# A change to a kernel

A Trainium2 kernel in raw Bass. Each change is traced through the code before it is run; then its result is given, and at the end why.

## The inputs

From the reference program:

~~~python
kernel_name = 'mk_cond_seq_d1_seqx_r4_90f3f4'
~~~

The reference program's inputs, by name, type and shape:

~~~text
x: float32 [8, 256, 256]
cond_1024: float32 [8, 256]
mask_BxS_bf1: bool [8, 256]
L0_cond_wq: float32 [256, 256]
L0_cond_bq: float32 [256]
L0_cond_wk: float32 [256, 256]
L0_cond_bk: float32 [256]
L0_cond_wv: float32 [256, 256]
L0_cond_bv: float32 [256]
L0_cond_wo: float32 [256, 256]
L0_cond_bo: float32 [256]
L0_cond_ln1_g: float32 [256]
L0_cond_ln1_b: float32 [256]
L0_cond_ada1_w: float32 [256, 512]
L0_cond_ada1_b: float32 [512]
L0_cond_ln2_g: float32 [256]
L0_cond_ln2_b: float32 [256]
L0_cond_ada2_w: float32 [256, 512]
L0_cond_ada2_b: float32 [512]
L0_cond_ff_w1: float32 [256, 1024]
L0_cond_ff_b1: float32 [1024]
L0_cond_ff_w2: float32 [1024, 256]
L0_cond_ff_b2: float32 [256]
~~~

## The kernel

This version passes the check below. Parts that the changes do not touch are left out, as marked.

~~~python
from contextlib import ExitStack
import concourse.bass as bass
from concourse import mybir
ALU = mybir.AluOpType
ACT = mybir.ActivationFunctionType
F32 = mybir.dt.float32
F32R = mybir.dt.float32r
U8 = mybir.dt.uint8
AX_X = mybir.AxisListType.X
P = 128
B, S, H, NH = 8, 256, 256, 16
HD = H // NH
ROT = HD // 2
FF = 4 * H
CC = H // P
TT = S // P
FC = FF // P
EPS = 1e-5
SCALE = float(HD) ** -0.5
MASKED = 1e30
G4 = 4
CHUNKS = 2 * NH // 2
SLOTS = 2 * NH // G4
HALF = NH // 2
ROW_MASK = 3 * HD
ROWS_A = ROW_MASK + 1
ROW_MAX = ROWS_A
ROWS_B = ROW_MAX + 2
W_QK, W_V = 0, CC * 2 * H
W_O = W_V + CC * H
W_1 = W_O + CC * H
W_2 = W_1 + CC * FF
W_ALL = W_2 + FC * H
W_CHUNK = 1024
VECS = {}
# ... lines 36 to 40 left out
N_VEC = _at
PARTS = ((0, 0), (1, 0), (0, 1))
def block_kernel(nc, x_d, condT_d, mask_row_d, mask_col_d, weights_d, ada_d, vecs_d, rope_d,
                 bo_d, bff2_d, ident_d, out_d):
    ctx = ExitStack()
    with ctx:
        def sb(name, shape, dt=F32):
            return ctx.enter_context(nc.sbuf_tensor(name, shape, dt))
        def ps(name, shape):
            return ctx.enter_context(nc.psum_tensor(name, shape, F32))
        def sem(name):
            return ctx.enter_context(nc.semaphore(name))
        x_sb = sb("x_sb", [P, B * TT, H])
# ... lines 54 to 57 left out
        ident = sb("ident", [P, P])
# ... lines 59 to 81 left out
        v_all = sb("v_all", [P, 4, TT, H])
# ... lines 83 to 89 left out
        xn = rows_n
# ... lines 91 to 94 left out
        ps_sc = ps("ps_sc", [P, 3, 2, S])
# ... lines 96 to 98 left out
        scratch = nc.dram_tensor("scratch", [2, 2, 2, 2, P, S], F32, kind="Internal").ap()
        mask_dram = nc.dram_tensor("mask_dram", [B, S], F32, kind="Internal").ap()
        BT = 4
        NBLK = B * TT // BT
        TB = BT * P
        h2s = qs[:, :, :, :].rearrange("p a h s -> p (a h s)").rearrange(
            "p (t l c n) -> p t l c n", t=NBLK, l=2, c=CC)
        mlp_room = ks[:, :, :, :].rearrange("p a h s -> p (a h s)")
        gs = mlp_room[:, 0:2 * 2 * TB].rearrange("p (f l n) -> p f l n", f=2, l=2)
        h2_32 = rcos[:, :, :].rearrange("p a s -> p (a s)").rearrange("p (c n) -> p c n", c=CC)
        g32 = rsin[:, :, :].rearrange("p a s -> p (a s)").rearrange("p (f n) -> p f n", f=2)
        y_sb = qk32[:, :, :]
        ps_t = ps_max
        ps_f = ps_sc[:, 0:2, :, :].rearrange("p f a s -> p f (a s)")
        ps_y = ps_m2[:, :, :].rearrange("p a (i c) -> p (a i) c", i=2)
        cond_in, x_in, small_in, ada_in = sem("cond_in"), sem("x_in"), sem("small_in"), sem("ada_in")
        w_in, w_hi, w_split = sem("w_in"), sem("w_hi"), sem("w_split")
        w_first_in, w_first_hi, w_first = sem("w_first_in"), sem("w_first_hi"), sem("w_first")
        stacks_set, v_ones_set, half_set = sem("stacks_set"), sem("v_ones_set"), sem("half_set")
        mask_ready, mask_out, mod_ready, mod_added, aff_half, aff_ready = (
            sem("mask_ready"), sem("mask_out"), sem("mod_ready"), sem("mod_added"), sem("aff_half"), sem("aff_ready"))
        norm_step, xn_ready, xn_turned, h_copied, h_hi, h_lo = (
            sem("norm_step"), sem("xn_ready"), sem("xn_turned"), sem("h_copied"), sem("h_hi"), sem("h_lo"))
        bo_added = sem("bo_added")
        qk_ready, qk_copied, v_ready, v_copied, v_ones_ready = (
            sem("qk_ready"), sem("qk_copied"), sem("v_ready"), sem("v_copied"), sem("v_ones_ready"))
        cos_done, sin_done, even_rotated, odd_rotated, qk_hi, qk_lo, qk_lo_odd = (
            sem("cos_done"), sem("sin_done"), sem("even_rotated"), sem("odd_rotated"), sem("qk_hi"), sem("qk_lo"),
            sem("qk_lo_odd"))
# ... lines 128 to 130 left out
        max_scores, max_taken, max_hi, max_lo, max_turned, max_copied = (
            sem("max_scores"), sem("max_taken"), sem("max_hi"), sem("max_lo"), sem("max_turned"), sem("max_copied"))
        scores_ready, exp_done, pv_done, o_copied, o_turned = (
            sem("scores_ready"), sem("exp_done"), sem("pv_done"), sem("o_copied"), sem("o_turned"))
        den_done, o_normed, on_turned, a_copied, a_hi, a_lo, attn_ready, attn_added = (
            sem("den_done"), sem("o_normed"), sem("on_turned"), sem("a_copied"), sem("a_hi"), sem("a_lo"),
            sem("attn_ready"), sem("attn_added"))
        var_ready, rstd_ready, n2_step, xn2_ready, xn2_turned, h2_copied, h2_hi, h2_lo, bff2_added = (
            sem("var_ready"), sem("rstd_ready"), sem("n2_step"), sem("xn2_ready"), sem("xn2_turned"), sem("h2_copied"), sem("h2_hi"), sem("h2_lo"),
            sem("bff2_added"))
        f_ready, g_done, g_hi, g_lo, ff2_done, y_added, out_written = (
            sem("f_ready"), sem("g_done"), sem("g_hi"), sem("g_lo"), sem("ff2_done"), sem("y_added"),
            sem("out_written"))
        def wait(eng, s, value):
            if not isinstance(value, int) or value > 0:
                eng.wait_ge(s, value)
        def lead(eng, *counts):
            for count in counts:
                if not isinstance(count, int):
                    eng.compute_val(count)
            eng.wait_ge(stacks_set, 1)
        def has(seq):
            return not isinstance(seq, int) or 0 <= seq < B
        def at(j, *which):
            return isinstance(j, int) and j in which
        def steps(eng, step):
            for j in range(-3, 1):
                step(j, j % 2)
            with eng.Fori(0, (B - 4) // 2) as i:
                step(2 * i + 1, 1)
                step(2 * i + 2, 0)
            for j in range(B - 3, B + 1):
                step(j, j % 2)
        def vec(name, k=0):
            col = VECS[name][0] + k
            return vecs[:, col:col + 1]
        EARLY = 100
        MISC = [
            (0, "max1", 0, max_copied, 2, 2),
            (1, "o1", -1, o_normed, 2, 2),
            (EARLY + 2, "xn", 3, h_copied, 1, 1),
            (2, "on", -1, a_copied, 1, 1),
            (EARLY + 4, "qk_even", 3, qk_copied, 2, 1),
            (4, "max0", 1, max_copied, 2, 1),
            (EARLY + 5, "qk_odd", 3, qk_copied, 2, 2),
            (5, "o0", 0, o_normed, 2, 1),
            (EARLY + 6, "proj_o", -1, attn_added, 1, 1),
            (EARLY + 7, "v", 3, v_copied, 1, 1),
        ]
        BANK = {name: n % 2 for n, (_, name, *_) in enumerate(MISC)}
        def wait_bank(pe, j, index):
# ... lines 182 to 193 left out
        def _(sp):
# ... lines 195 to 216 left out
            def load_max(par, turned, half):
                lead(sp, turned)
                sp.wait_ge(max_copied, turned)
                for l in range(2):
                    sp.dma_start(qs[ROW_MAX + l:ROW_MAX + l + 1, par, half * HALF:(half + 1) * HALF, :]
                                 .bitcast(F32),
                                 mT[l * HALF:(l + 1) * HALF, half, :].bitcast(F32)
                                 ).then_inc(maxrow_in[half], 16)
            def step(j, par):
                if has(j):
                    load_max(par, 2 * j + 2, 1)
                if has(j + 1):
                    if has(j - 1):
                        lead(sp, CHUNKS * j)
                        sp.wait_ge(scores_ready, CHUNKS * j)
                    else:
                        sp.wait_ge(stacks_set, 1)
                        sp.wait_ge(mask_out, 16)
                        sp.wait_ge(scratch_written, 16 * (j + 2))
                    load_stack(1 - par, mask_dram[bass.ds(j + 1, 1), :], 1)
                if has(j + 2):
                    lead(sp, j + 3)
                    sp.wait_ge(qk_lo_odd, j + 3)
                    sp.wait_ge(qk_lo, j + 3)
                    sp.wait_ge(qk_hi, j + 3)
                    if has(j):
                        lead(sp, 80 * (j + 1))
                        sp.wait_ge(stack_in[0], 80 * (j + 1))
                        sp.wait_ge(stack_in[1], 80 * (j + 1))
                    sp.dma_start(scratch[par].rearrange("k l e p s -> p (k l e) s"),
                                 parts[:, :, :, :, :].rearrange("p k l e s -> p (k l e) s").bitcast(F32)
                                 ).then_inc(scratch_written, 16)
                    lead(sp, 16 * (j + 3))
                    sp.wait_ge(scratch_written, 16 * (j + 3))
                    if has(j):
                        lead(sp, CHUNKS * j + CHUNKS // 2)
                        sp.wait_ge(scores_ready, CHUNKS * j + CHUNKS // 2)
                    else:
                        sp.wait_ge(stacks_set, 1)
                        sp.wait_ge(mask_out, 16)
                    load_stack(par, mask_dram[bass.ds(j + 2, 1), :], 0)
                if has(j + 1):
                    load_max(1 - par, 2 * j + 3, 0)
            steps(sp, step)
            for t in range(NBLK):
                sp.wait_ge(y_added, t + 1)
                sp.dma_start(out_d[2 * t:2 * t + 2].rearrange("b (t p) c -> p (b t) c", p=P),
                             y_sb).then_inc(out_written, 16)
            sp.wait_ge(out_written, 16 * NBLK)
        @block.gpsimd
        def _(pool):
            pool.memset(qs[0:64, :, :, :].bitcast(F32), 1.0)
            pool.memset(ks[0:64, :, :, :].bitcast(F32), -1.0).then_inc(stacks_set, 1)
            pool.memset(v_ones[:], 0.0).then_inc(v_ones_set, 1)
            pool.memset(minus_half[:], -0.5).then_inc(half_set, 1)
            def split_weights(n):
# ... lines 273 to 276 left out
                pool.tensor_tensor(wts[:, 1, cols], stage[:], wts[:, 0, cols].bitcast(F32),
                                   ALU.subtract).then_inc(w_split, 1)
            def inverse_deviation(n, count):
                pool.wait_ge(var_ready, count)
                pool.tensor_tensor(rstd[:, 0:n], var_eps[:, 0:n], minus_half[:, 0:n],
                                   ALU.pow).then_inc(rstd_ready, 1)
            def step(j, par):
                if has(j + 3):
                    if at(j, -3):
                        pool.wait_ge(half_set, 1)
                    else:
                        pool.wait_ge(xn_ready, j + 3)
                    inverse_deviation(TT, j + 4)
                if has(j + 2):
                    pool.wait_ge(qk_hi, j + 3)
                    pool.tensor_tensor(parts[:, :, 1, 1, :], rcos[:, 2:4, :],
                                       parts[:, :, 0, 1, :].bitcast(F32), ALU.subtract).then_inc(qk_lo_odd, 1)
                if has(j + 3):
                    pool.wait_ge(xn_ready, j + 4)
                    if at(j, -3):
                        pool.wait_ge(small_in, 16 * 7)
                    rows = x_sb[:, bass.ds((j + 3) * TT, TT), :]
                    pool.tensor_tensor(rows, rows, bo_bc[:].unsqueeze(1).to_broadcast([P, TT, H]),
                                       ALU.add).then_inc(bo_added, 1)
                if at(j, -3, -2, -1, 0):
                    split_weights(2 + j + 3)
                if has(j + 3):
                    pool.wait_ge(qk_copied, 2 * (j + 4))
                    wait(pool, even_rotated, j + 3)
                    pool.tensor_tensor(rsin[:], qk32[:],
                                       rope[:, 1:2, :].to_broadcast([P, 4, S]),
                                       ALU.mult).then_inc(sin_done, 1)
                    pool.wait_ge(sin_done, j + 4)
                    pool.wait_ge(cos_done, j + 4)
                    pool.tensor_tensor(rcos[:, 2:4, :], rcos[:, 2:4, :], rsin[:, 0:2, :],
                                       ALU.add).then_inc(odd_rotated, 1)
                if has(j + 1):
                    if at(j, -1):
                        pool.wait_ge(v_ones_set, 1)
                    pool.wait_ge(mask_ready, 2)
                    pool.wait_ge(v_copied, j + 2)
                    wait(pool, pv_done, SLOTS * j)
                    seq = v_all[:, bass.ds((j + 1) % 4, 1), :, :].rearrange("p a t c -> p (a t) c")
                    pool.tensor_copy(v_ones[:, 1 - par, :, :, 0:HD],
                                     seq.rearrange("p t (h d) -> p t h d", d=HD))
                    m = mask_col[:, bass.ds((j + 1) * TT, TT)]
                    pool.tensor_copy(v_ones[:, 1 - par, :, :, HD:HD + 1],
                                     m.unsqueeze(2).unsqueeze(3).to_broadcast([P, TT, NH, 1])
                                     ).then_inc(v_ones_ready, 1)
            steps(pool, step)
            for t in range(NBLK):
                inverse_deviation(BT, B + t + 1)
                pool.wait_ge(xn2_ready, t + 1)
                rows = x_sb[:, t * BT:(t + 1) * BT, :]
                pool.tensor_tensor(rows, rows, bff2_bc[:].unsqueeze(1).to_broadcast([P, BT, H]),
                                   ALU.add).then_inc(bff2_added, 1)
        @block.scalar
        def _(act):
            act.dma_start(x_sb[:, 0:TT, :], x_d[0].rearrange("(t p) c -> p t c", p=P)).then_inc(x_in, 16)
            act.dma_start(stage[:], weights_d[:, 0:W_CHUNK]).then_inc(w_first_in, 16)
            act.dma_start(qk32[:, :, :].rearrange("p a s -> p (a s)"),
                          weights_d[:, W_CHUNK:2 * W_CHUNK]).then_inc(w_first_in, 16)
            def copy_max(seq, half):
                act.wait_ge(max_turned, 2 * seq + half + 1)
                wait(act, maxrow_in[half], 32 * seq)
                act.activation(mT[:, half, :], ps_m2[0:2 * HALF, BANK[f"max{half}"], 0:S], ACT.Copy).then_inc(max_copied, 1)
            def load_weights(n):
                if n == 2:
                    act.wait_ge(w_first, 2)
                else:
                    act.wait_ge(w_split, n - 2)
                act.dma_start(stage[:], weights_d[:, n * W_CHUNK:(n + 1) * W_CHUNK]).then_inc(w_in, 16)
            def copy_out(seq, g):
                act.wait_ge(pv_done, SLOTS * seq + 2 * g + 2)
                wait(act, o_turned, 2 * seq + g // 2)
                act.activation(oT[:, g, :], ps_o[:, 0:S], ACT.Copy).then_inc(o_copied, 1)
            def step(j, par):
                if at(j, -3, -2, -1, 0):
                    load_weights(2 + j + 3)
                for s in range(SLOTS):
                    if has(j):
                        wait(act, pv_done, SLOTS * j + s - 1)
                        for c in (2 * s, 2 * s + 1):
                            act.wait_ge(scores_ready, CHUNKS * j + c + 1)
                            at_head = 2 * (c % 2)
                            act.activation(pT[:, s % 2, at_head:at_head + 2, :], ps_sc[:, c % 3, :, :],
                                           ACT.Exp, scale=SCALE).then_inc(exp_done, 1)
                    if s == 0 and has(j - 1):
                        copy_out(j - 1, 3)
                    if s in (2, 4, 6) and has(j):
                        copy_out(j, s // 2 - 1)
                    if s == 0 and has(j):
                        copy_max(j, 1)
                    if s == 1 and has(j + 2):
                        act.wait_ge(even_rotated, j + 3)
                        act.wait_ge(odd_rotated, j + 3)
                        wait(act, scratch_written, 16 * (j + 2))
                        act.activation(parts[:, :, 0, :, :].rearrange("p k e s -> p e k s"),
                                       rcos[:, :, :].rearrange("p (e k) s -> p e k s", e=2),
                                       ACT.Copy).then_inc(qk_hi, 1)
                    if s == 3 and has(j - 1):
                        act.wait_ge(on_turned, j + 1)
                        wait(act, a_lo, j)
                        for c in range(CC):
                            op = act.activation(aT32[:, c, :], ps_m2[:, BANK["on"], c * S:(c + 1) * S], ACT.Identity,
                                                bias=vec("bv", c))
                        op.then_inc(a_copied, 1)
                        act.wait_ge(a_copied, j)
                        wait(act, attn_ready, j)
                        act.activation(a_s[:, 0, :, :], aT32[:], ACT.Copy).then_inc(a_hi, 1)
                    if s == 2 and has(j + 3):
                        act.wait_ge(xn_turned, j + 4)
                        if at(j, -3):
                            act.wait_ge(aff_ready, 2)
# ... lines 391 to 403 left out
                    if s in (4, 5) and has(j + 3):
# ... lines 405 to 408 left out
                        for k in range(2):
                            op = act.activation(qk32[:, 2 * e + k, :], ps_m2[:, BANK[("qk_even", "qk_odd")[e]], k * S:(k + 1) * S],
                                                ACT.Identity, bias=vec("bqk", 2 * e + k))
                        op.then_inc(qk_copied, 1)
                    if s == 7 and has(j + 3):
                        act.wait_ge(v_ready, j + 4)
                        wait(act, v_ones_ready, j)
                        if at(j, -3):
                            act.wait_ge(mask_ready, 2)
                        for t in range(TT):
                            op = act.activation(
                                v_all[:, bass.ds((j + 3) % 4, 1), t, :].rearrange("p a c -> p (a c)"),
                                ps_m2[:, BANK["v"], t * H:(t + 1) * H], ACT.Copy,
                                scale=mask_col[:, bass.ds((j + 3) * TT + t, 1)])
                        op.then_inc(v_copied, 1)
            steps(act, step)
            def copy_norm2(t):
                act.wait_ge(xn2_turned, t + 1)
                wait(act, h2_lo, t)
                for c in range(CC):
                    for b in range(2):
                        op = act.activation(h2_32[:, c, b * S:(b + 1) * S],
                                            ps_t[:, c, b * S:(b + 1) * S], ACT.Identity,
                                            scale=aff[:, 1, 0, c, bass.ds(2 * t + b, 1)],
                                            bias=aff[:, 1, 1, c, bass.ds(2 * t + b, 1)])
                op.then_inc(h2_copied, 1)
            copy_norm2(0)
            for t in range(NBLK):
                for f in range(FC):
                    act.wait_ge(f_ready, t * FC + f + 1)
                    wait(act, g_lo, t * FC + f - 1)
                    act.activation(g32[:, f % 2, :], ps_f[:, f % 2, :], ACT.Gelu,
                                   bias=vec("ff_b1", f)).then_inc(g_done, 1)
                    if f == 4 and t + 1 < NBLK:
                        copy_norm2(t + 1)
        @block.vector
        def _(dve):
            dve.sem_inc(a_lo, 1)
            dve.wait_ge(small_in, 16 * 7)
            dve.tensor_copy(mask_col[:], mask_u8[:]).then_inc(mask_ready, 1)
            dve.tensor_scalar(mask_row[:], mrow_u8[:], -1.0, MASKED, ALU.add, ALU.mult).then_inc(mask_ready, 1)
            dve.wait_ge(w_first_in, 32)
            first = (stage[:], qk32[:, :, :].rearrange("p a s -> p (a s)"))
            for n in range(2):
                dve.tensor_copy(wts[:, 0, n * W_CHUNK:(n + 1) * W_CHUNK], first[n]).then_inc(w_first_hi, 1)
            for n in range(2):
                cols = slice(n * W_CHUNK, (n + 1) * W_CHUNK)
                dve.wait_ge(w_first_hi, n + 1)
                dve.tensor_tensor(wts[:, 1, cols], first[n], wts[:, 0, cols].bitcast(F32),
                                  ALU.subtract).then_inc(w_first, 1)
            for n in range(2):
                dve.wait_ge(mod_ready, 1)
# ... lines 461 to 467 left out
                for c in range(CC):
                    dve.tensor_scalar(aff[:, n, 0, c, :], ada_mod[:, n, CC + c, :], 1.0,
                                      vec(f"ln{n + 1}_g", c), ALU.add, ALU.mult)
                    dve.tensor_scalar(aff[:, n, 1, c, :], ada_mod[:, n, CC + c, :], 1.0,
                                      vec(f"ln{n + 1}_b", c), ALU.add, ALU.mult).then_inc(aff_half, 1)
                dve.wait_ge(aff_half, CC * (n + 1))
                dve.tensor_tensor(aff[:, n, 1, :, :], aff[:, n, 1, :, :], ada_mod[:, n, 0:CC, :],
                                  ALU.add).then_inc(aff_ready, 1)
            def norm_stats(seq_tile, n, step_sem, count, rstd_before):
                for t in range(n):
                    op = dve.bn_stats(stats[:, t, :], x_sb[:, bass.ds(seq_tile + t, 1), :].rearrange(
                        "p a c -> p (a c)"))
                op.then_inc(step_sem, 1)
                lead(dve)
                dve.wait_ge(step_sem, count + 1)
                for t in range(n):
                    op = dve.bn_aggr(mv[:, t, :], stats[:, t, :])
                op.then_inc(step_sem, 1)
                dve.wait_ge(step_sem, count + 2)
                wait(dve, rstd_ready, rstd_before)
                dve.tensor_scalar(var_eps[:, 0:n], mv[:, 0:n, 1:2].rearrange("p n a -> p (n a)"),
                                  EPS, None, ALU.add).then_inc(var_ready, 1)
            def norm_rows(seq_tile, n, rstd_count, ready):
                dve.wait_ge(rstd_ready, rstd_count)
                for t in range(n):
                    op = dve.tensor_scalar(xn[:, t, :], x_sb[:, bass.ds(seq_tile + t, 1), :].rearrange(
                        "p a c -> p (a c)"), mv[:, t, 0:1], rstd[:, t:t + 1], ALU.subtract, ALU.mult)
                op.then_inc(ready, 1)
            def split_max(seq, half):
                dve.wait_ge(max_taken, NH * seq + HALF * (half + 1))
                wait(dve, max_turned, 2 * (seq - 1) + half + 1)
                dve.tensor_copy(mparts[:, half, :, 0, :].bitcast(F32R), m32[:, half, :, :]).then_inc(max_hi, 1)
                dve.wait_ge(max_hi, 2 * seq + half + 1)
                dve.tensor_tensor(mparts[:, half, :, 1, :], m32[:, half, :, :], mparts[:, half, :, 0, :],
                                  ALU.subtract).then_inc(max_lo, 1)
            def normalise(seq, pair):
                bank = ps_m2[:, BANK[f"o{pair}"], :]
                dve.wait_ge(o_turned, 2 * seq + pair + 2)
                dve.reciprocal(rden[:], bank.rearrange("p (n d) -> p n d", d=2 * HD)[:, :, HD:HD + 1]
                               .rearrange("p n a -> p (n a)")).then_inc(den_done, 1)
                dve.wait_ge(den_done, 2 * seq + pair + 1)
                wait(dve, on_turned, seq + 1)
                num = bank.rearrange("p (g t j d) -> p g t j d", g=2, t=TT, j=G4)
                den = rden[:].rearrange("p (g t j) -> p g t j", g=2, t=TT)
                for t in range(TT):
                    op = dve.tensor_tensor(
                        o_n[:, t, pair * P:(pair + 1) * P].rearrange("p (g j d) -> p g j d", g=2, j=G4),
                        num[:, :, t, :, 0:HD],
                        den[:, :, t, :].unsqueeze(3).to_broadcast([P, 2, G4, HD]), ALU.mult)
                op.then_inc(o_normed, 1)
            def step(j, par):
                for s in range(SLOTS):
                    if has(j + 1):
                        for h in (2 * s, 2 * s + 1):
                            dve.wait_ge(max_scores, NH * (j + 1) + h + 1)
                            if h % HALF == 0:
                                wait(dve, max_lo, 2 * j + h // HALF + 1)
                            dve.tensor_reduce(
                                m32[:, h // HALF, :, h % HALF:h % HALF + 1].rearrange("p t a -> p (t a)"),
                                ps_max[:, h % 2, :].rearrange("p (t n) -> p t n", t=TT),
                                AX_X, ALU.max).then_inc(max_taken, 1)
                    if s == 0 and has(j + 3):
                        if isinstance(j, int) and j + 3 < 1:
                            dve.wait_ge(x_in, 16 * B)
                        norm_stats((j + 3) * TT, TT, norm_step, 2 * (j + 3), j + 3)
                    if s == 1 and has(j - 1):
                        normalise(j - 1, 1)
                    if s == 0 and has(j + 2):
                        dve.wait_ge(sin_done, j + 3)
                        dve.wait_ge(cos_done, j + 3)
                        dve.tensor_tensor(rcos[:, 0:2, :], rcos[:, 0:2, :], rsin[:, 2:4, :],
                                          ALU.subtract).then_inc(even_rotated, 1)
                    if s == 2 and has(j + 2):
                        dve.wait_ge(qk_hi, j + 3)
                        dve.wait_ge(even_rotated, j + 3)
                        dve.tensor_tensor(parts[:, :, 1, 0, :], rcos[:, 0:2, :],
                                          parts[:, :, 0, 0, :].bitcast(F32), ALU.subtract).then_inc(qk_lo, 1)
                    if s == 1 and has(j + 3):
                        wait(dve, xn_turned, j + 3)
                        norm_rows((j + 3) * TT, TT, j + 4, xn_ready)
                    if s == 3 and has(j + 3):
                        dve.wait_ge(h_hi, j + 4)
                        dve.tensor_tensor(hs[:, 1, :, :], h32, hs[:, 0, :, :].bitcast(F32),
                                          ALU.subtract).then_inc(h_lo, 1)
                    if s == 4 and has(j - 1):
                        dve.wait_ge(a_hi, j)
                        dve.tensor_tensor(a_s[:, 1, :, :], aT32[:], a_s[:, 0, :, :].bitcast(F32),
                                          ALU.subtract).then_inc(a_lo, 1)
                    if s == 3 and has(j + 1):
                        split_max(j + 1, 0)
                    if s == 6 and has(j - 1):
                        dve.wait_ge(attn_ready, j + 1)
                        dve.wait_ge(bo_added, j)
                        rows = x_sb[:, bass.ds((j - 1) * TT, TT), :]
                        dve.tensor_tensor(rows, ps_m2[:, BANK["proj_o"], :].rearrange("p (t c) -> p t c", t=TT), rows,
                                          ALU.add).then_inc(attn_added, 1)
                    if s == 5 and has(j):
                        normalise(j, 0)
                    if s == 6 and has(j + 3):
                        dve.wait_ge(qk_copied, 2 * (j + 4))
                        wait(dve, qk_lo, j + 3)
                        wait(dve, qk_lo_odd, j + 3)
                        dve.tensor_tensor(rcos[:], qk32[:], rope[:, 0:1, :].to_broadcast([P, 4, S]),
                                          ALU.mult).then_inc(cos_done, 1)
                    if s == 7 and has(j + 1):
                        split_max(j + 1, 1)
            steps(dve, step)
            def norm2(t):
                if t == 0:
                    dve.wait_ge(attn_added, B)
                    dve.wait_ge(xn_turned, B)
                else:
                    dve.wait_ge(xn2_turned, t)
                norm_stats(t * BT, BT, n2_step, 2 * t, B + t)
                norm_rows(t * BT, BT, B + t + 1, xn2_ready)
            def split_norm2(t):
                dve.wait_ge(h2_copied, t + 1)
                dve.tensor_copy(h2s[:, t, 0, :, :], h2_32).then_inc(h2_hi, 1)
                dve.wait_ge(h2_hi, t + 1)
                dve.tensor_tensor(h2s[:, t, 1, :, :], h2_32, h2s[:, t, 0, :, :].bitcast(F32),
                                  ALU.subtract).then_inc(h2_lo, 1)
            norm2(0)
            split_norm2(0)
            for t in range(NBLK):
                for f in range(FC):
                    dve.wait_ge(g_done, t * FC + f + 1)
                    wait(dve, ff2_done, t * FC + f - 1)
                    dve.tensor_copy(gs[:, f % 2, 0, :], g32[:, f % 2, :]).then_inc(g_hi, 1)
                    dve.wait_ge(g_hi, t * FC + f + 1)
                    dve.tensor_tensor(gs[:, f % 2, 1, :], g32[:, f % 2, :], gs[:, f % 2, 0, :].bitcast(F32),
                                      ALU.subtract).then_inc(g_lo, 1)
                    if f == 0 and t + 1 < NBLK:
                        norm2(t + 1)
                    if f == 5 and t + 1 < NBLK:
                        split_norm2(t + 1)
                dve.wait_ge(ff2_done, (t + 1) * FC)
                dve.wait_ge(bff2_added, t + 1)
                wait(dve, out_written, 16 * t)
                dve.tensor_tensor(y_sb, ps_y, x_sb[:, t * BT:(t + 1) * BT, :], ALU.add).then_inc(y_added, 1)
        @block.tensor
        def _(pe):
            for free in (o_turned, on_turned, attn_ready):
                pe.sem_inc(free, 1)
            pe.wait_ge(cond_in, 16)
            pe.wait_ge(ada_in, 16)
# ... lines 613 to 622 left out
            def w(l, col, n):
                return wts[:, l, col:col + n]
            def score_max(seq, par, h):
                if h % HALF == 0:
                    pe.wait_ge(stack_in[h // HALF], 80 * (seq + 1))
                wait(pe, max_taken, NH * seq + h - 1)
                for t in range(TT):
                    op = pe.matmul(ps_max[:, h % 2, t * S:(t + 1) * S],
                                   qs[0:ROWS_A, par, h, t * P:(t + 1) * P], ks[0:ROWS_A, par, h, :],
                                   start=True, stop=True)
                op.then_inc(max_scores, 1)
            def score_exp(seq, par, s):
                g, kt = s // 2, s % 2
                if s % (SLOTS // 2) == 0:
                    pe.wait_ge(maxrow_in[s // (SLOTS // 2)], 32 * (seq + 1))
                for c in (2 * s, 2 * s + 1):
                    wait(pe, exp_done, CHUNKS * seq + (c - 2 if c >= 3 else {0: 0, 1: -2, 2: -1}[c]))
                    for i in range(2):
                        h = g * G4 + 2 * (c % 2) + i
                        op = pe.matmul(ps_sc[:, c % 3, i, :], ks[0:ROWS_B, par, h, kt * P:(kt + 1) * P],
                                       qs[0:ROWS_B, par, h, :], start=True, stop=True)
                    op.then_inc(scores_ready, 1)
            def times_v(seq, par, s):
                g, kt = s // 2, s % 2
                if s == 0:
                    pe.wait_ge(v_ones_ready, seq + 1)
                pe.wait_ge(exp_done, CHUNKS * seq + 2 * s + 2)
                if kt == 0:
                    wait(pe, o_copied, NH // G4 * seq + g)
                for i in range(G4):
                    op = pe.matmul(ps_o[i * 32:(i + 1) * 32, 0:S], v_ones[:, par, kt, g * G4 + i, :],
                                   pT[:, s % 2, i, :], start=(kt == 0), stop=(kt == TT - 1))
                op.then_inc(pv_done, 1)
# ... lines 656 to 715 left out
            def step(j, par):
                def turns(place):
                    for index, (where, name, off, _, _, _) in enumerate(MISC):
                        if where == place and has(j + off):
                            wait_bank(pe, j, index)
                            misc(j, name)
                for s in range(SLOTS):
                    if has(j):
                        score_exp(j, par, s)
                    turns(EARLY + s)
                    if has(j + 1):
                        score_max(j + 1, 1 - par, 2 * s)
                        score_max(j + 1, 1 - par, 2 * s + 1)
                    if s == 0 and has(j - 1):
                        times_v(j - 1, 1 - par, SLOTS - 1)
                    if s > 0 and has(j):
                        times_v(j, par, s - 1)
                    turns(s)
            steps(pe, step)
            def turn_norm2(t):
                pe.wait_ge(xn2_ready, t + 1)
                wait(pe, h2_copied, t)
                for c in range(CC):
                    for i in range(BT):
                        op = pe.transpose(ps_t[:, c, i * P:(i + 1) * P], xn[:, i, c * P:(c + 1) * P], ident[:])
                op.then_inc(xn2_turned, 1)
            def ff1(t, f):
                if f == 0:
                    pe.wait_ge(h2_lo, t + 1)
                wait(pe, g_done, t * FC + f - 1)
                for n, (lw, la) in enumerate(PARTS):
                    for c in range(CC):
                        op = pe.matmul(ps_f[:, f % 2, :], w(lw, W_1 + c * FF + f * P, P), h2s[:, t, la, c, :],
                                       start=(n == 0 and c == 0), stop=(n == 2 and c == CC - 1))
                op.then_inc(f_ready, 1)
            def ff2(t, f):
                pe.wait_ge(g_lo, t * FC + f + 1)
                if f == 0:
                    wait(pe, y_added, t)
                for i in range(BT):
                    for n, (lw, la) in enumerate(PARTS):
                        op = pe.matmul(ps_y[:, i, :], gs[:, f % 2, la, i * P:(i + 1) * P],
                                       w(lw, W_2 + f * H, H), start=(f == 0 and n == 0 and i % 2 == 0),
                                       stop=(f == FC - 1 and n == 2), skip_group_check=True)
                op.then_inc(ff2_done, 1)
            pe.wait_ge(w_split, 4)
            turn_norm2(0)
            for t in range(NBLK):
                ff1(t, 0)
                ff1(t, 1)
                for f in range(FC):
                    ff2(t, f)
                    if f + 2 < FC:
                        ff1(t, f + 2)
                    if f == 2 and t + 1 < NBLK:
                        turn_norm2(t + 1)
def _chunks(a):
    c = a.shape[0] // P
    return a.reshape(c, P, -1).transpose(1, 0, 2).reshape(P, -1)
def kernel(**inputs):
    import numpy as np
    import concourse.bacc as bacc
    from concourse.bass_utils import run_bass_kernel_spmd
    a = {k.removeprefix("L0_cond_"): np.asarray(v) for k, v in inputs.items()}
    def rotary_columns(w, odd):
        return w.reshape(w.shape[0], NH, ROT, 2)[:, :, :, odd].transpose(0, 2, 1).reshape(w.shape[0], P)
# ... lines 782 to 804 left out
    args = [nc.dram_tensor(k, v.shape, mybir.dt.from_np(v.dtype), kind="ExternalInput").ap()
            for k, v in arrays.items()]
    out = nc.dram_tensor("out_dram", (B, S, H), F32, kind="ExternalOutput").ap()
# ... lines 808 to 811 left out
~~~

## The check

Each version is built for the chip and then run in the instruction-level simulator with its race detector on. The run must end, and the outputs must be finite and agree with the reference within bounds. A version can fail by a data race, a semaphore race, a deadlock, NaN or inf, wrong values, a read of memory that it has not written, or a refusal by the build. The simulator fills memory that was never written with NaN and refuses most reads of bytes that still belong to an earlier tile. The race detector takes semaphore waits and drains, with what follows from them, as order. Queue order serves between TensorE's matmuls and transposes, except in the row-tile case below; on another engine it does not order a compute instruction's write after an earlier compute instruction's read, whatever the distance. It also counts as data races, when nothing orders them, two engines on one PSUM bank and 32-partition quadrant, reads included; two matmuls from different row tiles of one tiling mode into one bank and quadrant; and two Pool instructions in which different Q7 cores both read or both write the same 16 partitions, the cores being counted from each operand's start partition. A wait on an engine's compute instruction covers its earlier compute instructions. Most reads of SBUF or PSUM bytes last written under another tensor's name are refused, padding included.

## Change 1, to the kernel above

~~~diff
--- before.py
+++ after.py
@@ -104,12 +104,14 @@
         h2s = qs[:, :, :, :].rearrange("p a h s -> p (a h s)").rearrange(
             "p (t l c n) -> p t l c n", t=NBLK, l=2, c=CC)
         mlp_room = ks[:, :, :, :].rearrange("p a h s -> p (a h s)")
-        gs = mlp_room[:, 0:2 * 2 * TB].rearrange("p (f l n) -> p f l n", f=2, l=2)
+        AHEAD = 4
+        gs = mlp_room[:, 0:AHEAD * 2 * TB].rearrange("p (f l n) -> p f l n", f=AHEAD, l=2)
         h2_32 = rcos[:, :, :].rearrange("p a s -> p (a s)").rearrange("p (c n) -> p c n", c=CC)
         g32 = rsin[:, :, :].rearrange("p a s -> p (a s)").rearrange("p (f n) -> p f n", f=2)
         y_sb = qk32[:, :, :]
         ps_t = ps_max
-        ps_f = ps_sc[:, 0:2, :, :].rearrange("p f a s -> p f (a s)")
+        ps_f = ps_sc[:, :, :, :].rearrange("p f a s -> p f (a s)")
+        xn2 = v_all[:, 0:BT // TT, :, :].rearrange("p a t c -> p (a t) c")
         ps_y = ps_m2[:, :, :].rearrange("p a (i c) -> p (a i) c", i=2)
         cond_in, x_in, small_in, ada_in = sem("cond_in"), sem("x_in"), sem("small_in"), sem("ada_in")
         w_in, w_hi, w_split = sem("w_in"), sem("w_hi"), sem("w_split")
@@ -138,9 +140,9 @@
         var_ready, rstd_ready, n2_step, xn2_ready, xn2_turned, h2_copied, h2_hi, h2_lo, bff2_added = (
             sem("var_ready"), sem("rstd_ready"), sem("n2_step"), sem("xn2_ready"), sem("xn2_turned"), sem("h2_copied"), sem("h2_hi"), sem("h2_lo"),
             sem("bff2_added"))
-        f_ready, g_done, g_hi, g_lo, ff2_done, y_added, out_written = (
-            sem("f_ready"), sem("g_done"), sem("g_hi"), sem("g_lo"), sem("ff2_done"), sem("y_added"),
-            sem("out_written"))
+        f_ready, g_done, g_hi, g_lo, ff2_done, y_ready, y_added, out_written = (
+            sem("f_ready"), sem("g_done"), sem("g_hi"), sem("g_lo"), sem("ff2_done"), sem("y_ready"), sem("y_added"),
+            [sem("out_written0"), sem("out_written1")])
         def wait(eng, s, value):
             if not isinstance(value, int) or value > 0:
                 eng.wait_ge(s, value)
@@ -172,7 +174,7 @@
             (2, "on", -1, a_copied, 1, 1),
             (EARLY + 4, "qk_even", 3, qk_copied, 2, 1),
             (4, "max0", 1, max_copied, 2, 1),
-            (EARLY + 5, "qk_odd", 3, qk_copied, 2, 2),
+            (5, "qk_odd", 3, qk_copied, 2, 2),
             (5, "o0", 0, o_normed, 2, 1),
             (EARLY + 6, "proj_o", -1, attn_added, 1, 1),
             (EARLY + 7, "v", 3, v_copied, 1, 1),
@@ -259,10 +261,12 @@
                     load_max(1 - par, 2 * j + 3, 0)
             steps(sp, step)
             for t in range(NBLK):
-                sp.wait_ge(y_added, t + 1)
-                sp.dma_start(out_d[2 * t:2 * t + 2].rearrange("b (t p) c -> p (b t) c", p=P),
-                             y_sb).then_inc(out_written, 16)
-            sp.wait_ge(out_written, 16 * NBLK)
+                for b in range(2):
+                    sp.wait_ge(y_added, 2 * t + b + 1)
+                    sp.dma_start(out_d[2 * t + b].rearrange("(t p) c -> p t c", p=P),
+                                 y_sb[:, b * TT:(b + 1) * TT, :]).then_inc(out_written[b], 16)
+            for b in range(2):
+                sp.wait_ge(out_written[b], 16 * NBLK)
         @block.gpsimd
         def _(pool):
             pool.memset(qs[0:64, :, :, :].bitcast(F32), 1.0)
@@ -325,11 +329,18 @@
                                      ).then_inc(v_ones_ready, 1)
             steps(pool, step)
             for t in range(NBLK):
+                wait(pool, xn2_ready, t)
                 inverse_deviation(BT, B + t + 1)
                 pool.wait_ge(xn2_ready, t + 1)
                 rows = x_sb[:, t * BT:(t + 1) * BT, :]
                 pool.tensor_tensor(rows, rows, bff2_bc[:].unsqueeze(1).to_broadcast([P, BT, H]),
                                    ALU.add).then_inc(bff2_added, 1)
+                pool.wait_ge(h2_copied, t + 1)
+                pool.wait_ge(scores_ready, CHUNKS * (B if t >= NBLK // 2 else B - 1))
+                pool.tensor_copy(h2s[:, t, 0, :, :], h2_32).then_inc(h2_hi, 1)
+                pool.wait_ge(h2_hi, t + 1)
+                pool.tensor_tensor(h2s[:, t, 1, :, :], h2_32, h2s[:, t, 0, :, :].bitcast(F32),
+                                   ALU.subtract).then_inc(h2_lo, 1)
         @block.scalar
         def _(act):
             act.dma_start(x_sb[:, 0:TT, :], x_d[0].rearrange("(t p) c -> p t c", p=P)).then_inc(x_in, 16)
@@ -367,7 +378,7 @@
                         copy_out(j, s // 2 - 1)
                     if s == 0 and has(j):
                         copy_max(j, 1)
-                    if s == 1 and has(j + 2):
+                    if s == 0 and has(j + 2):
                         act.wait_ge(even_rotated, j + 3)
                         act.wait_ge(odd_rotated, j + 3)
                         wait(act, scratch_written, 16 * (j + 2))
@@ -421,10 +432,15 @@
                                 ps_m2[:, BANK["v"], t * H:(t + 1) * H], ACT.Copy,
                                 scale=mask_col[:, bass.ds((j + 3) * TT + t, 1)])
                         op.then_inc(v_copied, 1)
-            steps(act, step)
+                    if s == 5 and at(j, B - 1):
+                        copy_norm2(0)
             def copy_norm2(t):
                 act.wait_ge(xn2_turned, t + 1)
-                wait(act, h2_lo, t)
+                if t == 0:
+                    act.wait_ge(qk_lo, B)
+                    act.wait_ge(qk_lo_odd, B)
+                else:
+                    act.wait_ge(h2_lo, t)
                 for c in range(CC):
                     for b in range(2):
                         op = act.activation(h2_32[:, c, b * S:(b + 1) * S],
@@ -432,15 +448,20 @@
                                             scale=aff[:, 1, 0, c, bass.ds(2 * t + b, 1)],
                                             bias=aff[:, 1, 1, c, bass.ds(2 * t + b, 1)])
                 op.then_inc(h2_copied, 1)
-            copy_norm2(0)
-            for t in range(NBLK):
-                for f in range(FC):
-                    act.wait_ge(f_ready, t * FC + f + 1)
-                    wait(act, g_lo, t * FC + f - 1)
-                    act.activation(g32[:, f % 2, :], ps_f[:, f % 2, :], ACT.Gelu,
-                                   bias=vec("ff_b1", f)).then_inc(g_done, 1)
-                    if f == 4 and t + 1 < NBLK:
-                        copy_norm2(t + 1)
+            def gelu(n):
+                f = n % FC
+                act.wait_ge(f_ready, n + 1)
+                wait(act, g_lo, n - 1)
+                act.activation(g32[:, n % 2, :], ps_f[:, n % 3, :], ACT.Gelu,
+                               bias=vec("ff_b1", f)).then_inc(g_done, 1)
+                wait(act, ff2_done, n - AHEAD + 1)
+                act.activation(gs[:, n % AHEAD, 0, :], ps_f[:, n % 3, :], ACT.Gelu,
+                               bias=vec("ff_b1", f)).then_inc(g_hi, 1)
+            steps(act, step)
+            for n in range(NBLK * FC):
+                gelu(n)
+                if n % FC == 4 and n // FC + 1 < NBLK:
+                    copy_norm2(n // FC + 1)
         @block.vector
         def _(dve):
             dve.sem_inc(a_lo, 1)
@@ -487,10 +508,10 @@
                 wait(dve, rstd_ready, rstd_before)
                 dve.tensor_scalar(var_eps[:, 0:n], mv[:, 0:n, 1:2].rearrange("p n a -> p (n a)"),
                                   EPS, None, ALU.add).then_inc(var_ready, 1)
-            def norm_rows(seq_tile, n, rstd_count, ready):
+            def norm_rows(rows, seq_tile, n, rstd_count, ready):
                 dve.wait_ge(rstd_ready, rstd_count)
                 for t in range(n):
-                    op = dve.tensor_scalar(xn[:, t, :], x_sb[:, bass.ds(seq_tile + t, 1), :].rearrange(
+                    op = dve.tensor_scalar(rows[:, t, :], x_sb[:, bass.ds(seq_tile + t, 1), :].rearrange(
                         "p a c -> p (a c)"), mv[:, t, 0:1], rstd[:, t:t + 1], ALU.subtract, ALU.mult)
                 op.then_inc(ready, 1)
             def split_max(seq, half):
@@ -516,6 +537,10 @@
                         den[:, :, t, :].unsqueeze(3).to_broadcast([P, 2, G4, HD]), ALU.mult)
                 op.then_inc(o_normed, 1)
             def step(j, par):
+                if has(j + 3):
+                    if isinstance(j, int) and j + 3 < 1:
+                        dve.wait_ge(x_in, 16 * B)
+                    norm_stats((j + 3) * TT, TT, norm_step, 2 * (j + 3), j + 3)
                 for s in range(SLOTS):
                     if has(j + 1):
                         for h in (2 * s, 2 * s + 1):
@@ -527,9 +552,13 @@
                                 ps_max[:, h % 2, :].rearrange("p (t n) -> p t n", t=TT),
                                 AX_X, ALU.max).then_inc(max_taken, 1)
                     if s == 0 and has(j + 3):
-                        if isinstance(j, int) and j + 3 < 1:
-                            dve.wait_ge(x_in, 16 * B)
-                        norm_stats((j + 3) * TT, TT, norm_step, 2 * (j + 3), j + 3)
+                        wait(dve, xn_turned, j + 3)
+                        norm_rows(xn, (j + 3) * TT, TT, j + 4, xn_ready)
+                    if s == 1 and at(j, B - 1):
+                        norm_stats(0, BT, n2_step, 0, B)
+                    if s == 2 and at(j, B - 1):
+                        dve.wait_ge(v_ones_ready, B)
+                        norm_rows(xn2, 0, BT, B + 1, xn2_ready)
                     if s == 1 and has(j - 1):
                         normalise(j - 1, 1)
                     if s == 0 and has(j + 2):
@@ -537,14 +566,11 @@
                         dve.wait_ge(cos_done, j + 3)
                         dve.tensor_tensor(rcos[:, 0:2, :], rcos[:, 0:2, :], rsin[:, 2:4, :],
                                           ALU.subtract).then_inc(even_rotated, 1)
-                    if s == 2 and has(j + 2):
+                    if s == 1 and has(j + 2):
                         dve.wait_ge(qk_hi, j + 3)
                         dve.wait_ge(even_rotated, j + 3)
                         dve.tensor_tensor(parts[:, :, 1, 0, :], rcos[:, 0:2, :],
                                           parts[:, :, 0, 0, :].bitcast(F32), ALU.subtract).then_inc(qk_lo, 1)
-                    if s == 1 and has(j + 3):
-                        wait(dve, xn_turned, j + 3)
-                        norm_rows((j + 3) * TT, TT, j + 4, xn_ready)
                     if s == 3 and has(j + 3):
                         dve.wait_ge(h_hi, j + 4)
                         dve.tensor_tensor(hs[:, 1, :, :], h32, hs[:, 0, :, :].bitcast(F32),
@@ -572,38 +598,34 @@
                     if s == 7 and has(j + 1):
                         split_max(j + 1, 1)
             steps(dve, step)
-            def norm2(t):
-                if t == 0:
-                    dve.wait_ge(attn_added, B)
-                    dve.wait_ge(xn_turned, B)
-                else:
-                    dve.wait_ge(xn2_turned, t)
-                norm_stats(t * BT, BT, n2_step, 2 * t, B + t)
-                norm_rows(t * BT, BT, B + t + 1, xn2_ready)
-            def split_norm2(t):
-                dve.wait_ge(h2_copied, t + 1)
-                dve.tensor_copy(h2s[:, t, 0, :, :], h2_32).then_inc(h2_hi, 1)
-                dve.wait_ge(h2_hi, t + 1)
-                dve.tensor_tensor(h2s[:, t, 1, :, :], h2_32, h2s[:, t, 0, :, :].bitcast(F32),
-                                  ALU.subtract).then_inc(h2_lo, 1)
-            norm2(0)
-            split_norm2(0)
-            for t in range(NBLK):
-                for f in range(FC):
-                    dve.wait_ge(g_done, t * FC + f + 1)
-                    wait(dve, ff2_done, t * FC + f - 1)
-                    dve.tensor_copy(gs[:, f % 2, 0, :], g32[:, f % 2, :]).then_inc(g_hi, 1)
-                    dve.wait_ge(g_hi, t * FC + f + 1)
-                    dve.tensor_tensor(gs[:, f % 2, 1, :], g32[:, f % 2, :], gs[:, f % 2, 0, :].bitcast(F32),
-                                      ALU.subtract).then_inc(g_lo, 1)
-                    if f == 0 and t + 1 < NBLK:
-                        norm2(t + 1)
-                    if f == 5 and t + 1 < NBLK:
-                        split_norm2(t + 1)
-                dve.wait_ge(ff2_done, (t + 1) * FC)
-                dve.wait_ge(bff2_added, t + 1)
-                wait(dve, out_written, 16 * t)
-                dve.tensor_tensor(y_sb, ps_y, x_sb[:, t * BT:(t + 1) * BT, :], ALU.add).then_inc(y_added, 1)
+            def add_residual(t):
+                for b in range(2):
+                    if b == 0:
+                        dve.wait_ge(y_ready, t + 1)
+                    else:
+                        dve.wait_ge(ff2_done, (t + 1) * FC)
+                    dve.wait_ge(bff2_added, t + 1)
+                    wait(dve, out_written[b], 16 * t)
+                    dve.tensor_tensor(y_sb[:, b * TT:(b + 1) * TT, :], ps_y[:, b * TT:(b + 1) * TT, :],
+                                      x_sb[:, t * BT + b * TT:t * BT + (b + 1) * TT, :],
+                                      ALU.add).then_inc(y_added, 1)
+            for n in range(NBLK * FC):
+                t, f = n // FC, n % FC
+                dve.wait_ge(g_done, n + 1)
+                dve.wait_ge(g_hi, n + 1)
+                dve.tensor_tensor(gs[:, n % AHEAD, 1, :], g32[:, n % 2, :],
+                                  gs[:, n % AHEAD, 0, :].bitcast(F32), ALU.subtract).then_inc(g_lo, 1)
+                if f == 3 and t > 0:
+                    add_residual(t - 1)
+                if t + 1 < NBLK:
+                    if f == 0:
+                        if t == 0:
+                            dve.wait_ge(attn_added, 4)
+                        norm_stats((t + 1) * BT, BT, n2_step, 2 * (t + 1), B + t + 1)
+                    if f == 1:
+                        dve.wait_ge(xn2_turned, t + 1)
+                        norm_rows(xn2, (t + 1) * BT, BT, B + t + 2, xn2_ready)
+            add_residual(NBLK - 1)
         @block.tensor
         def _(pe):
             for free in (o_turned, on_turned, attn_ready):
@@ -723,6 +745,10 @@
                     if has(j):
                         score_exp(j, par, s)
                     turns(EARLY + s)
+                    if s == 4 and at(j, B - 1):
+                        turn_norm2(0)
+                    if at(j, B) and s in (1, 2, 4, 5):
+                        ff1({1: 0, 2: 1, 4: 2, 5: 3}[s])
                     if has(j + 1):
                         score_max(j + 1, 1 - par, 2 * s)
                         score_max(j + 1, 1 - par, 2 * s + 1)
@@ -731,44 +757,54 @@
                     if s > 0 and has(j):
                         times_v(j, par, s - 1)
                     turns(s)
-            steps(pe, step)
             def turn_norm2(t):
                 pe.wait_ge(xn2_ready, t + 1)
-                wait(pe, h2_copied, t)
+                if t == 0:
+                    pe.wait_ge(max_taken, NH * B)
+                else:
+                    pe.wait_ge(h2_copied, t)
                 for c in range(CC):
                     for i in range(BT):
-                        op = pe.transpose(ps_t[:, c, i * P:(i + 1) * P], xn[:, i, c * P:(c + 1) * P], ident[:])
+                        op = pe.transpose(ps_t[:, c, i * P:(i + 1) * P], xn2[:, i, c * P:(c + 1) * P], ident[:])
                 op.then_inc(xn2_turned, 1)
-            def ff1(t, f):
+            def ff1(n):
+                t, f = n // FC, n % FC
                 if f == 0:
                     pe.wait_ge(h2_lo, t + 1)
-                wait(pe, g_done, t * FC + f - 1)
-                for n, (lw, la) in enumerate(PARTS):
+                if n == 0:
+                    pe.wait_ge(w_split, 4)
+                if n < 3:
+                    pe.wait_ge(exp_done, CHUNKS * B)
+                else:
+                    pe.wait_ge(g_hi, n - 2)
+                for k, (lw, la) in enumerate(PARTS):
                     for c in range(CC):
-                        op = pe.matmul(ps_f[:, f % 2, :], w(lw, W_1 + c * FF + f * P, P), h2s[:, t, la, c, :],
-                                       start=(n == 0 and c == 0), stop=(n == 2 and c == CC - 1))
+                        op = pe.matmul(ps_f[:, n % 3, :], w(lw, W_1 + c * FF + f * P, P), h2s[:, t, la, c, :],
+                                       start=(k == 0 and c == 0), stop=(k == 2 and c == CC - 1))
                 op.then_inc(f_ready, 1)
-            def ff2(t, f):
-                pe.wait_ge(g_lo, t * FC + f + 1)
-                if f == 0:
-                    wait(pe, y_added, t)
+            def ff2(n):
+                t, f = n // FC, n % FC
+                pe.wait_ge(g_lo, n + 1)
                 for i in range(BT):
-                    for n, (lw, la) in enumerate(PARTS):
-                        op = pe.matmul(ps_y[:, i, :], gs[:, f % 2, la, i * P:(i + 1) * P],
-                                       w(lw, W_2 + f * H, H), start=(f == 0 and n == 0 and i % 2 == 0),
-                                       stop=(f == FC - 1 and n == 2), skip_group_check=True)
+                    if f == 0 and i % 2 == 0:
+                        if t == 0:
+                            pe.wait_ge(attn_added, B)
+                        else:
+                            pe.wait_ge(y_added, 2 * (t - 1) + i // 2 + 1)
+                    for k, (lw, la) in enumerate(PARTS):
+                        op = pe.matmul(ps_y[:, i, :], gs[:, n % AHEAD, la, i * P:(i + 1) * P],
+                                       w(lw, W_2 + f * H, H), start=(f == 0 and k == 0 and i % 2 == 0),
+                                       stop=(f == FC - 1 and k == 2), skip_group_check=True)
+                    if f == FC - 1 and i == 1:
+                        op.then_inc(y_ready, 1)
                 op.then_inc(ff2_done, 1)
-            pe.wait_ge(w_split, 4)
-            turn_norm2(0)
-            for t in range(NBLK):
-                ff1(t, 0)
-                ff1(t, 1)
-                for f in range(FC):
-                    ff2(t, f)
-                    if f + 2 < FC:
-                        ff1(t, f + 2)
-                    if f == 2 and t + 1 < NBLK:
-                        turn_norm2(t + 1)
+            steps(pe, step)
+            for n in range(NBLK * FC):
+                ff2(n)
+                if n + AHEAD < NBLK * FC:
+                    ff1(n + AHEAD)
+                if n % FC == 2 and n // FC + 1 < NBLK:
+                    turn_norm2(n // FC + 1)
 def _chunks(a):
     c = a.shape[0] // P
     return a.reshape(c, P, -1).transpose(1, 0, 2).reshape(P, -1)
~~~

### Trace

1. Inventory.
- Views: `gs` grows to 4 slots in `ks`, `ps_f` covers all three `ps_sc` banks, and `xn2` is a view of `v_all[:, 0:2]`.
- Semaphores: `y_ready` is new and `out_written` becomes a pair.
- MISC: `qk_odd` moves from EARLY+5 to 5.
- SP: two half stores per block.
- Pool: a wait on `xn2_ready`, then the `h2s` split.
- ACT: `qk_hi` goes to s=0, `copy_norm2(0)` runs inside step 7, and `gelu` writes both `g32` and the `gs` high part.
- DVE: `norm_stats` leads the step, `norm_rows` is at s=0, `qk_lo` at s=1, block 0's norm is in step 7, and `add_residual` works by halves.
- PE: `turn_norm2(0)` in step 7, `ff1(0..3)` in step 8, then a flat loop over 32.

2. Sizes. `ks` holds 2·16·256 = 8192 elements per partition. `gs` takes 4·2·512 = 4096, exactly parity 0. `h2s` takes 4·2048 = 8192, with t=0,1 in parity 0 of `qs` and t=2,3 in parity 1. `ps_f` is 3 × 512 fp32, one 2 KiB bank each. `xn2` is 4 × 256. Each view keeps its tensor's name, and no SBUF tensor is added.

3. MISC. Banks follow list index, which is unchanged. The issue order max0, qk_odd, o0 also stays: turns(4), then turns(5) in list order. ACT at s=5 waits for qk_odd after its exps. PE reaches turns(5) through `score_max` and `times_v(j,4)`, which need only `exp_done` up to 16j+10 and DVE's reductions. DVE's `normalise(j,0)` follows its s=5 reductions. No cycle shows; `wait_bank`, `misc` and some ACT lines are left out.

4. Can `qk_hi` at s=0 deadlock? It needs `even_rotated` j+3, which DVE issues at s=0 after the reductions and `norm_rows`. `norm_rows` needs `rstd_ready` j+4, and Pool issues that before its `wait_ge(qk_hi, j + 3)`. `xn_turned` j+3 and `sin_done` j+3 come from step j-1. ACT's own earlier waits at s=0 are met by PE at s=0. The chain is acyclic. `qk_lo` at s=1 still waits on `qk_hi`, and `cos_done` at s=6 waits on both low parts before rewriting `rcos`.

5. Moved statistics. `bn_stats` overwrites `stats` after the previous `wait_ge(step_sem, count + 2)` covered `bn_aggr`. `bn_aggr` overwrites `mv` after a wait on a newer DVE instruction than the last `norm_rows`. `var_eps` waits for `rstd_ready`. At j=7, `norm_stats(0, BT, n2_step, 0, B)` reads sequences 0 and 1, whose residuals were added in steps 1 and 2, with many own-engine waits since, `den_done` among them.

6. `xn2` over `v_all` slots 0 and 1: does anything still read them? Sequences 4 and 5 were the last writers, and Pool's `v_ones` copy the reader. `dve.wait_ge(v_ones_ready, B)` covers both. Pool needs `v_copied` 8 (ACT, j=4) and `pv_done` 48, then leaves its steps and serves `var_ready` 9. `rstd_ready` 9 therefore arrives without needing DVE beyond s=1. Later blocks wait for `xn2_turned`.

7. `rstd` for block t is overwritten only after `wait(pool, xn2_ready, t)`. The bff2 add waits `xn2_ready` t+1, so the rows have been read. DVE's last residual additions to rows of blocks 1 to 3 precede that same semaphore.

8. `turn_norm2(0)` writes `ps_max` after `max_taken` 128; step 7 issues no `score_max`. ACT reads it after `xn2_turned` 1 and writes `rcos` after `qk_lo` 8 and `qk_lo_odd` 8. PE's s=4 stop depends on DVE s=2, which depends on PE turns(1), already issued. The functions called inside `step` are defined before `steps(...)` runs.

9. Pool split. For t=0 and 1, `scores_ready` 112 means sequence 6, the last user of `qs` parity 0, is finished. For t=2 and 3, 128 covers sequence 7. DMA writes to those rows precede the scores through `stack_in` and `maxrow_in`. `h2_hi` is waited before the subtract. Next `copy_norm2` waits `h2_lo` t. Pool touches only SBUF here.

10. Step 8 on PE. `ff1(0)` needs `h2_lo` 1, from Pool after ACT's step 7, and `exp_done` 128; neither needs DVE's step 8. `ff1(3)` at s=5 waits `g_hi` 1, so ACT must leave step 8. ACT's waits there are `pv_done` 64 (PE s=0), `on_turned` 9 (turns(2)), `a_lo` 8 (one pre-increment plus seven) and `attn_ready` 8. All are reachable before PE s=5. `gelu(0)` then needs only `f_ready` 1. No cycle.

11. `gelu(0)` writes `g32` over `rsin`; ACT waited for `even_rotated` 8 and `odd_rotated` 8 at j=5. It writes `gs` over `ks` parity 0, past sequence 6 by the `scores_ready` waits before its exps. For n, `g32` reuse waits `g_lo` n-1 (reader n-2), `gs` reuse waits `ff2_done` n-3 (reader n-4), and DVE's low part inherits that through `g_hi`. `ff1(n)` waits `g_hi` n-2, both reads of trip n-3, the previous owner of bank n%3.

12. Middle trip with the residual. DVE adds block 0 at n=11, while PE's `ff2(8)` waits `y_added` 1. DVE at 11 needs `g_hi` 12, thus `ff2_done` 8 and `f_ready` 12. `ff1(11)` was issued after `ff2(7)`, before `ff2(8)`. It closes exactly. `turn_norm2(1)` at n=2 needs DVE's n=1 rows, and `ff1(8)` after `ff2(4)` needs ACT's copy after gelu(4), already fed. Blocks 2 and 3 repeat at +8.

13. `ps_y` banks: i=0,1 lie in bank 0 and i=2,3 in bank 1. `y_ready` fires on the last matmul of i=1 at f=7, so in the last block DVE can read bank 0 while PE writes bank 1. The Trainium skill's PSUM page counts a collision per bank and quadrant, so these are clean. `start` at i=0 and 2 clears each bank once, and i=1,3 then overwrite, per the same page's flag rule. `ff2(0)` waits `attn_added` 8, which follows DVE's `normalise` and, through `a_lo`, ACT's reads.

14. Stores. `y_sb` half b is rewritten after `out_written[b]` 16t, so each semaphore has one DMA in flight. SP waits 2t+b+1, last value 8, then 64 on each. `qk32` was free after `sin_done` 8 and `cos_done` 8. Shapes are [128, 2, 256] on both sides. `w_split` 4 completes all six weight chunks (6144 columns).

15. Weighing. No fault was found on the printed lines. The riskiest access is `ff1(3)`, inside step 8 waiting on post-step gelu work, with the reuse of its bank; `pe.wait_ge(g_hi, n - 2)` orders it and ACT's step 8 needs nothing later from PE. The forecast is a pass, with the omitted `misc` and `wait_bank` lines as residual risk.

Verdict before the run: it passes the check (chance of passing: 83 in 100).

### Result

The version passed the check.

## Why change 1 passed

A near version failed with a semaphore race:

~~~text
SemaphoreRace: DVE (I-2390) waits for semaphore $178 out_written >= 16, which can be met by SP (I-318) (incremented it to 16) and also by SP (I-320) (incremented it to 32): on hardware the wait may pass after either.
~~~

From that version to this one:

~~~diff
--- before.py
+++ after.py
@@ -143,5 +143,5 @@
         f_ready, g_done, g_hi, g_lo, ff2_done, y_ready, y_added, out_written = (
             sem("f_ready"), sem("g_done"), sem("g_hi"), sem("g_lo"), sem("ff2_done"), sem("y_ready"), sem("y_added"),
-            sem("out_written"))
+            [sem("out_written0"), sem("out_written1")])
         def wait(eng, s, value):
             if not isinstance(value, int) or value > 0:
@@ -265,6 +265,7 @@
                     sp.wait_ge(y_added, 2 * t + b + 1)
                     sp.dma_start(out_d[2 * t + b].rearrange("(t p) c -> p t c", p=P),
-                                 y_sb[:, b * TT:(b + 1) * TT, :]).then_inc(out_written, 16)
-            sp.wait_ge(out_written, 16 * B)
+                                 y_sb[:, b * TT:(b + 1) * TT, :]).then_inc(out_written[b], 16)
+            for b in range(2):
+                sp.wait_ge(out_written[b], 16 * NBLK)
         @block.gpsimd
         def _(pool):
@@ -605,5 +606,5 @@
                         dve.wait_ge(ff2_done, (t + 1) * FC)
                     dve.wait_ge(bff2_added, t + 1)
-                    wait(dve, out_written, 16 * (2 * t + b - 1))
+                    wait(dve, out_written[b], 16 * t)
                     dve.tensor_tensor(y_sb[:, b * TT:(b + 1) * TT, :], ps_y[:, b * TT:(b + 1) * TT, :],
                                       x_sb[:, t * BT + b * TT:t * BT + (b + 1) * TT, :],
~~~

The output path is where this change could most easily have broken. Each block now goes out as two DMAs, and the second can be issued while the first is still in flight. The near version counted both on one `out_written`, with DVE waiting for `16 * (2 * t + b - 1)`. Its first non-zero wait is 16, at t=1, b=0. The message says either SP (I-318) or SP (I-320) can meet it. Only SP's stores raise `out_written`, so the ones that bring it to 16 and 32 are the two half stores of block 0. The second could satisfy the wait while the first still reads the half of `y_sb` about to be overwritten.

In the passing version the store ends in `.then_inc(out_written[b], 16)`, and DVE runs `wait(dve, out_written[b], 16 * t)` before rewriting half b. That DVE write raises `y_added` to 2t+b+1, for which SP waits before the next store on the same semaphore. So each semaphore has at most one DMA in flight, and 16t has one meaning. The old kernel had one store per block, held back by `y_added` and `16 * t`, which protected its single semaphore.

The deciding rule comes from the message. The Trainium skill's DMA page gives the chip side: two DMAs in flight on one semaphore can fill each other's count. The near version on a chip: not run.

The trace in hindsight. The forecast was right. Step 14 decided it: "each semaphore has one DMA in flight" is exactly what the near version lacked, though step 15 ranked `ff1(3)` as riskiest.

Step 10 has two slips. "from Pool after ACT's step 7" is false: `copy_norm2(0)` runs at s=5 inside that step. "ACT's waits there are" gives an incomplete list: `copy_out(7, 3)` also waits for `o_turned` 15 (one pre-increment plus 14), and `a_hi` for `a_copied` 8. Both can be met, so its conclusion stands.

Step 3's "need only" is also false: `times_v(j, 4)` has `kt == 0` and waits for `o_copied` 4j+2, which ACT's `copy_out(j, 1)` supplies at s=4, before its wait for `qk_odd`. Step 4's "met by PE at s=0" is too narrow: among ACT's earlier waits at s=0, `maxrow_in[1]` 32j comes from SP's step j-1, and in the first steps the weight waits are met by DVE's `w_first` or Pool's `w_split`. None of these closes a cycle.

Step 3 rests on the left-out `misc`, `wait_bank` and ACT lines. The result settles in the simulator that moving `qk_odd` causes no deadlock or bank conflict there.

To carry over. When one DMA store is split into several that can be in flight together, check for every intermediate wait on their completion that each increment it does not count is ordered after the wait or after the increments it counts, for example through one semaphore per buffer half with a wait before its reuse.
